# A change to a kernel

A Trainium2 kernel in raw Bass. Each change is traced through the code before it is run; then its result is given, and at the end why.

## The inputs

From the reference program:

~~~python
kernel_name = 'mk_vit_tower_d1_tok_img768_r4_baa32f'
~~~

The reference program's inputs, by name, type and shape:

~~~text
x: float32 [128, 3, 64, 64]
L0_tok_W: float32 [192, 768]
L0_tok_b: float32 [192]
L0_attn_W_attn: float32 [192, 576]
L0_attn_b_attn: float32 [576]
L0_attn_W_proj: float32 [192, 192]
L0_attn_b_proj: float32 [192]
L0_ffn_norm_scale: float32 [192]
L0_ffn_gate_w: float32 [16, 192]
L0_ffn_gate_b: float32 [16]
L0_ffn_mlp1_w: float32 [16, 768, 192]
L0_ffn_mlp1_b: float32 [16, 768]
L0_ffn_mlp2_w: float32 [16, 192, 384]
L0_ffn_mlp2_b: float32 [16, 192]
~~~

## The kernel

This version passes the check below. Parts that the changes do not touch are left out, as marked.

~~~python
import math
from contextlib import ExitStack
import numpy as np
import concourse.bass as bass
from concourse import mybir
ALU = mybir.AluOpType
ACT = mybir.ActivationFunctionType
AX_X = mybir.AxisListType.X
F32 = mybir.dt.float32
BF16 = mybir.dt.bfloat16
I32 = mybir.dt.int32
U32 = mybir.dt.uint32
P = 128
TOKENS = 2048
TILES = TOKENS // P
# ... lines 16 to 97 left out
def build(nc, x, consts, w_tok, b_tok, w_qkv, b_qkv, w_proj, nscale, w_gate, b_gate,
          w1, b1, w2, b2, out):
    routed = nc.dram_tensor("routed_rows", (SPARE + P, ROW), F32, kind="Internal").ap()
    with ExitStack() as ctx:
# ... lines 102 to 228 left out
        names = ("embedded h0_ready stats1_ready mv1_ready ve1_ready rstd1_ready xn_ready xn_turned xnT_ready "
                 "qk_done v_done rope_c_ready rope_s_ready qk_ready v_ready q_turned k_turned qT_ready k_spread_ready scores_done "
                 "half_s_ready sc1_ready rmax_ready sc2_ready prob_ready rsum_ready rinv_done rinv_ready p_pair_ready pT_ready "
                 "p_spread_ready pv_done yT_ready proj_done h1_ready stats2_ready mv2_ready "
# ... lines 233 to 288 left out
        def slots_of(pair, n):
            if pair is None:
# ... lines 291 to 373 left out
        def _(pe):
            mm, turn = nc.tensor.matmul, nc.tensor.transpose
            def bank_free(*owed):
                for name, count in owed:
                    wait(pe, s[name], count)
# ... lines 379 to 416 left out
            def project(t):
                pe.wait_ge(s["yT_ready"], t + 1)
                for c in range(YCH):
                    last = mm(ps_p, yT[:, c, :], wproj_sb[:, c, :], start=(c == 0), stop=(c == YCH - 1))
                last.then_inc(s["proj_done"], 1)
# ... lines 422 to 473 left out
                first_whole(j, buf, True, (0,))
            def first_end(j, buf):
                pe.wait_ge(r["rT_ready"], 4)
                first_whole(j, buf, True, (1,))
                first_rest(j, buf, False).then_inc(r["first_done"], 1)
            def second_layer(j, buf, expert):
                pe.wait_ge(r["act_ready"], j + 1)
                wait(pe, r["y_out_ready"], j - 1)
                for c in range(ICH):
                    last = mm(ps_yo[buf % 2], act_sb[buf % 4][:, c, :],
                              w2_sb[:, bass.ds(expert, 1), c, :].rearrange("p a f -> p (a f)"),
                              start=(c == 0), stop=(c == ICH - 1))
                last.then_inc(r["experts_done"], 1)
            def expert_of(j):
                return pe.value_load(table_i[0:1, 0, bass.ds(j, 1)], min_val=0, max_val=EXPERTS - 1)
            def turn_early(pair):
                for j in (2 * pair, 2 * pair + 1):
                    pe.wait_ge(rows_in[j], 16)
                    for c in range(2):
                        a = c * (DIM - P)
                        last = turn(ps_rT_early[j % 4][:, c, :], rows[j][:, a:a + P], ident)
                    last.then_inc(r["rows_turned"], 1)
            def second_early(j):
                second_layer(j, j, expert_of(j))
            pe.wait_ge(wtok_in, 16)
            def drain_ranks(t):
                bank_free(("place_ready", t), ("rope_s_ready", TILES))
                rank(t)
            def drain_weights(t):
                bank_free(("combT_ready", t), ("tT_ready", t + 2) if t < TILES - 3 else ("sc1_ready", TILES))
                turn_weights(t)
            def drain_project(t):
                bank_free(("h1_ready", t), ("v_ready", TILES))
                project(t)
            def drain_turn(t):
                bank_free(("tT_ready", t), ("xnT_ready", TILES), ("combT_ready", min(t - 1, TILES - 3)))
                turn_halves(t, ps_tT, packet[t % PACKETS], "t_row_ready", "t_turned")
            def drain_gate(t):
                bank_free(("top_i_ready", t), ("qT_ready", TILES))
                gate(t)
            def drain_bias(t):
                bank_free(("base_full", t), ("h0_ready", TILES))
                if t >= TILES - 3:
                    bank_free(("tT_ready", t + 2))
                experts_bias(t)
            def drain_values(t):
                bank_free(("yT_ready", t), ("place_ready", TILES - 5))
                values(t, t % 2)
            def drain(n):
                last = TILES - 1
                if n == TILES + 1:
                    bank_free(("qT_ready", last), ("top_i_ready", last - 3))
                    turn_halves(last, ps_qT, qk[:, 0:DIM], "qk_ready", "q_turned")
                    bank_free(("k_spread_ready", last))
                    turn_halves(last, ps_kT, qk[:, DIM:2 * DIM], "qk_ready", "k_turned")
# ... lines 529 to 566 stand in the diff
                    return drain(n)
                par = n % 2
                if 1 < n < FILLING:
                    bank_free(("h0_ready", n))
                    embed(n, par, 16 * (n // 2 + 1))
                if tile(1) is not None:
                    bank_free(("xnT_ready", seen(1, 1)), ("tT_ready", seen(5, 1)))
                    turn_halves(tile(1), ps_xT, xn, "xn_ready", "xn_turned")
                if tile(2) is not None:
                    bank_free(("qT_ready", seen(2, 1)), ("top_i_ready", seen(5, 1)))
                    turn_halves(tile(2), ps_qT, qk[:, 0:DIM], "qk_ready", "q_turned")
                    bank_free(("k_spread_ready", seen(2, 1)))
                    turn_halves(tile(2), ps_kT, qk[:, DIM:2 * DIM], "qk_ready", "k_turned")
                if tile(5) is not None:
                    bank_free(("tT_ready", seen(5, 1)), ("xnT_ready", seen(1)))
# ... lines 582 to 590 stand in the diff
                if tile(6) is not None:
                    bank_free(("place_ready", seen(6, 1)), ("yT_ready", seen(3, 1)))
                    if tile(6) >= TILES - 2:
                        bank_free(("h1_ready", TILES))
                    rank(tile(6))
                    if tile(6) == TILES - 1:
                        mm(ps_cnt_late, ones_bf[:], chosen[:], start=True, stop=False)
                        mm(ps_cnt_late, ones_bf[:], chosen_before[:], start=False, stop=True).then_inc(counted, 1)
                    bank_free(("combT_ready", seen(6, 1)), ("sc1_ready", seen(2, 1)))
                    turn_weights(tile(6))
                if tile(4) is not None:
                    bank_free(("h1_ready", seen(4, 1)), ("v_ready", seen(1, 1)))
                    project(tile(4))
                if tile(0) is not None and n >= FILLING:
                    t = tile(0)
                    bank_free(("h0_ready", seen(0, 1)), ("base_full", seen(6, 1)))
                    embed(t, par, 16 * (t // 2 + 1))
                if n == 0:
                    embed(0, 0, 16)
                    bank_free(("h0_ready", 1))
                    embed(1, 1, 16)
                    pe.wait_ge(consts_in, 16)
                    pe.wait_ge(wqkv_in, 32)
                    pe.wait_ge(setup_pool, 3)
                    pe.wait_ge(setup_act, 2)
                if n == 2:
                    pe.wait_ge(wsmall_in, 16 * 6)
                    pe.wait_ge(setup_dve, 3)
# ... lines 619 to 624 stand in the diff
                if tile(6) is not None:
                    bank_free(("base_full", seen(6, 1)), ("h0_ready", seen(0)))
                    if tile(6) >= TILES - 3:
                        bank_free(("tT_ready", seen(5)))
                    if tile(6) == TILES - 1:
                        first_end(0, 0)
                        bank_free(("top_i_ready", TILES))
                        first_layer(1, 1, False)
                    experts_bias(tile(6))
                if tile(1) is not None:
                    bank_free(("v_ready", seen(1, 1)), ("h1_ready", seen(4)))
                    v_product(tile(1))
                if tile(3) is not None:
                    bank_free(("yT_ready", seen(3, 1)), ("place_ready", seen(6)))
                    values(tile(3), (n - 3) % 2)
                if n == TILES + 4:
                    bank_free(("place_ready", TILES - 2), ("base_full", TILES - 3))
                    first_begin(0, 0)
            unrolled(STAGES, TILES, step)
            first_layer(2, 2, True)
            first_layer(3, 3, False)
            pe.wait_ge(s["combT_ready"], TILES)
            pe.wait_ge(table_step, TABLE_STEPS)
            for i, a in enumerate((0, 1, 2, 10)):
                mm(ps_tab[:, i * FINAL:(i + 1) * FINAL], of_tile[0:FINAL, a:a + 1], ident[0:FINAL, 0:FINAL],
                   start=True, stop=True)
            mm(ps_valid, of_tile[0:FINAL, 3:4].to_broadcast([FINAL, P]), ident[0:FINAL, 0:FINAL],
               start=True, stop=True).then_inc(table_turned, 1)
            pe.wait_ge(s["base_full"], TILES)
            second_early(0)
            pe.wait_ge(r["rT_ready"], 2)
            turn_early(2)
            first_layer(4, 4, True)
            pe.wait_ge(table_ready, 1)
            pe.wait_ge(pad_to_ready, 1)
            second_early(1)
            first_layer(5, 5, False)
            for j in range(2, EARLY):
                second_early(j)
            pe.wait_ge(s["row_i_ready"], TILES)
            for j in (EARLY, EARLY + 1):
                turn_rows(j, j, 16)
            def r_step(pair, seen, n):
                for i, (j, buf) in enumerate(slots_of(pair(1), n - 1)):
                    first_layer(j, buf, i == 0)
                if isinstance(pair(2), int) and pair(2) < EARLY_PAIRS:
                    experts = []
                else:
                    experts = [expert_of(j) for j, buf in slots_of(pair(2), n - 2)]
                for j, buf in slots_of(pair(0), n):
                    turn_rows(j, buf, 16 * (j // NX + 1) if isinstance(j, int) else (j - buf) * (16 // NX) + 16)
                for (j, buf), expert in zip(slots_of(pair(2), n - 2), experts):
                    second_layer(j, buf, expert)
            pipeline(pe, R_STAGES, R_PAIRS, r_step, NX // 2, SLOTS // 2, EARLY_PAIRS + 1)
        @block.scalar
        def _(act):
            def copy(dst, src):
                return nc.scalar.activation(dst, src, ACT.Copy)
            for tile_T in (xnT, tT):
                act.wait_ge(setup_pool, 1)
                copy(tile_T[HALF:HALF + 1, 1, :], ones_bf[HALF:HALF + 1, :]).then_inc(setup_act, 1)
            def move(t, dst, src, done, free, ready):
                act.wait_ge(s[done], t + 1)
                wait(act, s[free], t)
                copy(dst, src).then_inc(s[ready], 1)
            def spread_keys(t):
                act.wait_ge(s["k_turned"], t + 1)
                wait(act, s["scores_done"], t)
                for h in range(HH):
                    last = nc.scalar.activation(
                        k_spread[:, :, :, h], ps_kT.rearrange("p c (j i k) -> p c j i k", j=PAIRS, i=2),
                        ACT.Copy, scale=const("head", HALF)[:, h:h + 1])
                last.then_inc(s["k_spread_ready"], 1)
            def spread_probs(t):
                act.wait_ge(s["pT_ready"], t + 1)
                wait(act, s["pv_done"], t)
                for j in range(PAIRS):
                    a = j * GROUP
                    last = copy(p_spread[a:a + GROUP, :, a:a + GROUP], pT[a:a + GROUP])
                last.then_inc(s["p_spread_ready"], 1)
            def gate(j, buf):
                b = buf % 2
                act.wait_ge(r["first_done"], j + 1)
                wait(act, r["act_ready"], j - 1)
                for c in range(ICH):
                    a = c * P
                    last = nc.scalar.activation(gate_act[b][:, a:a + P], ps_glu[b][:, a:a + P], ACT.Silu,
                                                bias=weights_of(j, buf)[:, GLU_B + c:GLU_B + c + 1], scale=ALPHA)
                last.then_inc(r["gate_ready"], 1)
            def copy_w1(j, buf, expert):
                over = j - 2 if isinstance(j, int) and j < EARLY else j - 1
                wait(act, r["first_done"], over)
                wait(act, r["gate_ready"], over)
                wait(act, r["lin_ready"], over)
                copy(weights_of(j, buf)[:], w1_sb[:, bass.ds(expert, 1), :].rearrange("p a f -> p (a f)")
                     ).then_inc(r["w1_ready"], 1)
            def turned_rows(j, buf):
                act.wait_ge(r["rows_turned"], j + 1)
                copy(rT[buf % 2][:], ps_rT[buf % 2]).then_inc(r["rT_ready"], 1)
            def note_weight(j, buf, expert):
                wait(act, r["y_out_ready"], j - NX + 1)
                nc.scalar.activation(row_w[:, buf:buf + 1], rows[buf][:, bass.ds(expert + W_AT, 1)], ACT.Copy,
                                     scale=1.0 / ALPHA).then_inc(r["noted"], 1)
            def expert_of(j):
                return act.value_load(table_i[0:1, 0, bass.ds(j, 1)], min_val=0, max_val=EXPERTS - 1)
            early = {}
            def turned_early(pair):
                for j in (2 * pair, 2 * pair + 1):
# ... lines 733 to 744 stand in the diff
                    move(tile(2), qT[:], ps_qT, "q_turned", "scores_done", "qT_ready")
                    t = tile(2)
                    act.wait_ge(s["v_done"], t + 1)
                    wait(act, s["pv_done"], t - 1)
                    copy(v_sb[:, t % 2, 0:DIM], ps_v).then_inc(s["v_ready"], 1)
                last = TILES - 1
                def turn_t():
                    if tile(5) is not None:
                        move(tile(5), tT[0:HALF], ps_tT, "t_turned", "gated", "tT_ready")
                def turn_y(t):
                    move(t, yT[:], ps_yT, "pv_done", "proj_done", "yT_ready")
                def turn_comb():
                    if tile(6) is not None:
                        move(tile(6), combT[:], turned_weights_of(tile(6)), "comb_turned", "b2_done", "combT_ready")
                if n <= TILES:
                    turn_t()
                    if tile(4) is not None:
                        turn_y(tile(4))
                    if tile(2) is not None:
                        spread_keys(tile(2))
                    turn_comb()
                    if tile(3) is not None:
# ... lines 767 to 790 stand in the diff
                    act.wait_ge(s["gain_ready"], t + 1)
                    wait(act, s["t_row_ready"], t)
                    nc.scalar.activation(normed[:], h1[:], ACT.Identity, bias=shift[:, 0:1], scale=roots[:, 0:1]
# ... lines 794 to 799 stand in the diff
                    act.wait_ge(experts_in, 16 * LOADS_E * EXPERTS)
                    for j in range(2):
                        early[j] = expert_of(j)
                        copy_w1(j, j, early[j])
                if tile(5) is not None:
                    t = tile(5)
                    act.wait_ge(s["top_d_ready"], t + 1)
                    wait(act, s["top_w_ready"], t)
                    nc.scalar.activation(top_e[:], top_d[:], ACT.Exp, accum_out=esum[:]).then_inc(s["top_e_ready"], 1)
# ... lines 809 to 814 stand in the diff
            unrolled(STAGES, TILES, step)
            gate(0, 0)
            copy_w1(3, 3, early[3])
            gate(1, 1)
            copy_w1(4, 4, early[4])
            gate(2, 2)
            copy_w1(5, 5, early[5])
            turned_early(2)
            gate(3, 3)
            for j in range(EARLY):
                note_weight(j, j, early[j])
            gate(4, 4)
            gate(5, 5)
            act.wait_ge(table_ready, 1)
            new = [(j, j) for j in (EARLY, EARLY + 1)]
            experts = [expert_of(j) for j, buf in new]
            for at, e in zip(new, experts):
                copy_w1(*at, e)
            for at in new:
                turned_rows(*at)
            for at, e in zip(new, experts):
                note_weight(*at, e)
            def r_step(pair, seen, n):
                new, old = slots_of(pair(0), n), slots_of(pair(1), n - 1)
                experts = [act.value_load(table_i[0:1, 0, bass.ds(j, 1)], min_val=0, max_val=EXPERTS - 1)
                           for j, buf in new]
                for at in old[0:1]:
                    gate(*at)
                for at, e in list(zip(new, experts))[0:1 if old else 2]:
                    copy_w1(*at, e)
                for at in new:
                    turned_rows(*at)
                for at in old[1:2]:
                    gate(*at)
                if old:
                    for at, e in list(zip(new, experts))[1:2]:
                        copy_w1(*at, e)
                for at, e in zip(new, experts):
                    note_weight(*at, e)
            pipeline(act, R_STAGES, R_PAIRS, r_step, NX // 2, SLOTS // 2, EARLY_PAIRS + 1)
        @block.vector
        def _(dve):
            V = nc.vector
            V.memset(chosen_before[:], 0.0).then_inc(s["chosen_before_ready"], 1)
            dve.wait_ge(setup_pool, 3)
            dve.wait_ge(consts_in, 16)
            V.tensor_copy(before_bf[:], const("before")).then_inc(setup_dve, 1)
            V.tensor_copy(head_i[:], const("heads"))
            V.tensor_copy(token_i[:], const("token")).then_inc(setup_dve, 1)
            pke = [P, TOPK, EXPERTS]
            phk = [P, HEADS, SEQ]
            def h0_of(t):
                return h0[:, bass.ds(t, 1), :].rearrange("p a d -> p (a d)")
            def scale_norm():
                dve.wait_ge(wsmall_in, 16 * 6)
# ... lines 870 to 904 left out
            def score_first(t):
# ... lines 906 to 910 left out
            def score_second(t):
# ... lines 912 to 915 left out
            def score_max(t):
                dve.wait_ge(s["sc1_ready"], t + 1)
                V.tensor_reduce(rmax[:], sc1[:], AX_X, ALU.max).then_inc(s["rmax_ready"], 1)
            def score_minus_max(t):
# ... lines 920 to 923 left out
            def prob_sum(t):
                dve.wait_ge(s["prob_ready"], t + 1)
                V.tensor_reduce(rsum[:], prob[:], AX_X, ALU.add).then_inc(s["rsum_ready"], 1)
            def prob_inverse(t):
                dve.wait_ge(s["rsum_ready"], t + 1)
                V.reciprocal(rinv[:], rsum[:]).then_inc(s["rinv_done"], 1)
            def prob_inverse_own(t):
                dve.wait_ge(s["rinv_done"], t + 1)
                wait(dve, s["p_pair_ready"], 2 * t)
                V.tensor_tensor(rinv_own[:], rinv[:].unsqueeze(1).to_broadcast([P, 2, HEADS]),
                                const("odd").unsqueeze(2).to_broadcast([P, 2, HEADS]), ALU.mult
                                ).then_inc(s["rinv_ready"], 1)
            def normalise(t):
                dve.wait_ge(s["rinv_ready"], t + 1)
                for i in range(2):
                    V.tensor_tensor(p_pair[:, :, i], prob[:], rinv_own[:, i].unsqueeze(2).to_broadcast(phk), ALU.mult
                                    ).then_inc(s["p_pair_ready"], 1)
            def turn_probs(t):
                dve.wait_ge(s["p_pair_ready"], 2 * (t + 1))
                wait(dve, s["p_spread_ready"], t)
                V.transpose(pT[:].rearrange("p h q -> p (h q)"), p_pair[:].rearrange("p h i k -> p (h i k)")
                            ).then_inc(s["pT_ready"], 1)
            def attn_add(t):
                dve.wait_ge(s["proj_done"], t + 1)
                wait(dve, s["base_ready"], t)
                wait(dve, s["normed_ready"], t)
                V.tensor_tensor(h1[:], ps_p, h0_of(t), ALU.add).then_inc(s["h1_ready"], 1)
            def attn_stats(t):
                dve.wait_ge(s["h1_ready"], t + 1)
                alone(dve)
                V.bn_stats(stats2[:], h1[:]).then_inc(s["stats2_ready"], 1)
            def attn_aggr(t):
                dve.wait_ge(s["stats2_ready"], t + 1)
                alone(dve)
                V.bn_aggr(mv2[:], stats2[:]).then_inc(s["mv2_ready"], 1)
            def norm2(t):
                dve.wait_ge(s["normed_ready"], t + 1)
                wait(dve, scattered[t % PACKETS], rows_out(t, t % PACKETS))
                V.tensor_tensor(packet[t % PACKETS][:, 0:DIM], normed[:], nscale_bc[:], ALU.mult
                                ).then_inc(s["t_row_ready"], 1)
# ... lines 964 to 999 left out
                V.tensor_copy(packet[t % PACKETS][:, ID_AT:ID_AT + 1].bitcast(I32), token_i[:, t:t + 1]
                              ).then_inc(s["token_ready"], 1)
            def place_all(t):
                dve.wait_ge(s["ranked"], t + 1)
                if isinstance(t, int) and t == TILES - 1:
                    dve.wait_ge(counted, 1)
                V.tensor_tensor(place[:], ranks_of(t), const("region"), ALU.add).then_inc(s["place_ready"], 1)
                V.tensor_tensor(chosen_before[:], chosen_before[:], chosen[:], ALU.add
                                ).then_inc(s["chosen_before_ready"], 1)
            def place_chosen(t):
                dve.wait_ge(s["place_ready"], t + 1)
                V.tensor_tensor(onehot_r[:], onehot[:], place[:].unsqueeze(1).to_broadcast(pke), ALU.mult
                                ).then_inc(s["onehot_r_ready"], 1)
            def place_sum(t):
                buf = t % PACKETS
                dve.wait_ge(s["onehot_r_ready"], t + 1)
                wait(dve, scattered[buf], rows_out(t, buf))
                with nc.allow_low_precision("row numbers are whole"):
                    V.tensor_reduce(row_i[buf][:], onehot_r[:], AX_X, ALU.add).then_inc(s["row_i_ready"], 1)
            def add_bias(t):
                dve.wait_ge(s["b2_done"], t + 1)
                dve.wait_ge(s["base_ready"], t + 1)
                bt = base[:, bass.ds(t, 1), :].rearrange("p a d -> p (a d)")
                V.tensor_tensor(bt, bt, bias_of(t), ALU.add).then_inc(s["base_full"], 1)
            def linear(j, buf):
                b = buf % 2
                dve.wait_ge(r["first_done"], j + 1)
                wait(dve, r["act_ready"], j - 1)
                V.tensor_tensor(lin[b].rearrange("p (c t) -> p c t", c=ICH),
                                ps_lin[b][:, 0:INNER].rearrange("p (c t) -> p c t", c=ICH),
                                weights_of(j, buf)[:, LIN_B:LIN_B + ICH].unsqueeze(2).to_broadcast([P, ICH, P]), ALU.add
                                ).then_inc(r["lin_ready"], 1)
                dve.wait_ge(r["lin_ready"], j + 1)
                V.tensor_scalar(lin[b], lin[b], 1.0 + LIMIT, 1.0 - LIMIT, ALU.min, ALU.max
                                ).then_inc(r["clip_ready"], 1)
            def product(j, buf):
                b = buf % 2
                dve.wait_ge(r["clip_ready"], j + 1)
                dve.wait_ge(r["gate_ready"], j + 1)
                wait(dve, r["experts_done"], j - 3)
                V.scalar_tensor_tensor(act_sb[buf % 4].rearrange("p c t -> p (c t)"), gate_act[b], SILU_LIMIT, lin[b],
                                       ALU.min, ALU.mult).then_inc(r["act_ready"], 1)
            def weigh(j, buf):
                dve.wait_ge(r["experts_done"], j + 1)
                wait(dve, added[buf % ADDS], owed_to(j - NY, buf))
                dve.wait_ge(r["noted"], j + 1)
                V.scalar_tensor_tensor(row_to[:, buf % NY:buf % NY + 1], rows[buf][:, ID_AT:ID_AT + 1].bitcast(I32),
                                       float(TOKENS - 1), pad_to[:, bass.ds(j, 1)], ALU.min, ALU.max
                                       ).then_inc(r["row_to_ready"], 1)
                V.tensor_scalar(y_out[buf % NY], ps_yo[buf % 2], row_w[:, buf:buf + 1], None, ALU.mult
                                ).then_inc(r["y_out_ready"], 1)
            early_made = [0]
            def etab(needs, op, *args):
                if needs:
                    dve.wait_ge(early_step, needs)
# ... lines 1055 to 1065 stand in the diff
                etab(3, V.tensor_scalar, fjump[:], full[:], -float(P), float(REGION), ALU.mult, ALU.add)
                etab(4, V.tensor_scalar, fpassed[:], fend[:], const("tile_e"), None, ALU.is_le)
                etab(4, V.tensor_scalar, fends_at[:], fend[:], const("next_e"), None, ALU.is_equal)
                etab(4, V.tensor_scalar, capped[:, 1:EXPERTS + 1], fend[:], float(EARLY), float(P), ALU.min, ALU.mult)
                assert early_made[0] == EARLY_SOON
            def early_table():
                etab(6, V.tensor_tensor, fjumped[:], fpassed[:], fjump[:], ALU.mult)
                etab(6, V.tensor_reduce, e_column[4], fpassed[:], AX_X, ALU.add)
                etab(7, V.tensor_reduce, e_column[7], fends_at[:], AX_X, ALU.max)
                etab(8, V.tensor_tensor, taken[:, 0:EXPERTS], capped[:, 1:EXPERTS + 1], capped[:, 0:EXPERTS], ALU.subtract)
                etab(9, V.tensor_reduce, e_column[5], fjumped[:], AX_X, ALU.add)
                etab(10, V.tensor_scalar, e_column[0], e_column[4], float(EXPERTS - 1), None, ALU.min)
                etab(11, V.scalar_tensor_tensor, e_column[2], e_column[7], 16.0, const("owed_e"), ALU.mult, ALU.add)
                etab(13, V.tensor_tensor, e_column[1], e_column[5], const("spot_e"), ALU.add)
                etab(15, V.tensor_scalar, e_column[3], e_column[2], -16.0, None, ALU.add)
                etab(14, V.tensor_copy, pad_to[:, 0:EARLY], zero_row[:, 0:EARLY])
                assert early_made[0] == EARLY_STEPS
            def early_done():
                dve.wait_ge(early_turned, 1)
                V.tensor_copy(table_i[:, :, 0:EARLY], ps_etab.rearrange("p (a j) -> p a j", a=4)).then_inc(early_ready, 1)
            def first_biases():
                dve.wait_ge(b1_turned, 1)
                dve.wait_ge(experts_in, 16 * LOADS_E * EXPERTS)
                b1_now = ps_b1.rearrange("p (e g c) -> p e g c", e=EXPERTS, g=2)
                V.tensor_scalar(w1_sb[:, :, GLU_B:GLU_B + ICH], b1_now[:, :, 0], ALPHA, None, ALU.mult).then_inc(setup_dve, 1)
                V.tensor_scalar(w1_sb[:, :, LIN_B:LIN_B + ICH], b1_now[:, :, 1], 1.0, None, ALU.add).then_inc(setup_dve, 1)
            def step(tile, seen, n):
# ... lines 1093 to 1116 stand in the diff
                    at(6, place_chosen)
# ... lines 1118 to 1140 stand in the diff
                at(5, top_max)
# ... lines 1142 to 1154 stand in the diff
                    at(6, add_bias)
            unrolled(STAGES, TILES, step)
            made = [0]
            def tab(needs, op, *args):
                if needs:
                    dve.wait_ge(table_step, needs)
                op(*args).then_inc(table_step, 1)
                made[0] += 1
            column = [of_tile[:, i:i + 1] for i in range(11)]
            pee = [P, EXPERTS, EXPERTS]
            linear(0, 0)
            dve.wait_ge(counted, 1)
            tab(0, V.scalar_tensor_tensor, cnt_i[:], ps_cnt_late, float(P - 1), taken[:, 0:EXPERTS], ALU.add, ALU.subtract)
            tab(0, V.tensor_tensor, cnt[:, 0:EXPERTS], ps_cnt_late, taken[:, 0:EXPERTS], ALU.subtract)
            tab(1, V.tensor_scalar, cnt_i2[:], cnt_i[:], P.bit_length() - 1, None, ALU.logical_shift_right)
            tab(2, V.tensor_tensor, key[:], cnt[:, 0:EXPERTS], const("tie"), ALU.add)
            tab(3, V.tensor_copy, ntile[:], cnt_i2[:])
            tab(4, V.tensor_tensor, above, key[:].unsqueeze(1).to_broadcast(pee), key[:].unsqueeze(2).to_broadcast(pee), ALU.is_ge)
            tab(6, V.tensor_tensor, above_n, above, ntile[:].unsqueeze(1).to_broadcast(pee), ALU.mult)
            tab(7, V.tensor_reduce, tend[:], above_n, AX_X, ALU.add)
            tab(8, V.tensor_tensor, first[:], tend[:], ntile[:], ALU.subtract)
            tab(8, V.tensor_scalar, passed[:], tend[:], const("tile"), None, ALU.is_le)
            tab(8, V.tensor_scalar, ends_at[:], tend[:], const("next"), None, ALU.is_equal)
            tab(9, V.tensor_scalar, begun[:], first[:], const("tile"), None, ALU.is_le)
            tab(9, V.tensor_scalar, inside[:], first[:], -float(P), const("past"), ALU.mult, ALU.subtract)
            tab(12, V.tensor_tensor, mine[:], begun[:], passed[:], ALU.subtract)
            tab(13, V.scalar_tensor_tensor, at_row[:], inside[:], -float(P), const("region"), ALU.add, ALU.add)
            tab(13, V.tensor_tensor, left[:], cnt[:, 0:EXPERTS], inside[:], ALU.subtract)
            linear(1, 1)
            product(0, 0)
            tab(15, V.tensor_tensor, at_row[:], at_row[:], taken[:, 0:EXPERTS], ALU.add)
            tab(17, V.tensor_tensor, at_mine[:], at_row[:], mine[:], ALU.mult)
            tab(17, V.tensor_tensor, lefts[:], left[:], mine[:], ALU.mult)
            tab(17, V.tensor_tensor, numbers[:], const("expert"), mine[:], ALU.mult)
            tab(11, V.tensor_reduce, column[7], ends_at[:], AX_X, ALU.max)
            tab(14, V.tensor_reduce, column[5], mine[:], AX_X, ALU.add)
            tab(18, V.tensor_reduce, column[4], at_mine[:], AX_X, ALU.add)
            tab(19, V.tensor_reduce, column[3], lefts[:], AX_X, ALU.add)
            tab(20, V.tensor_reduce, column[0], numbers[:], AX_X, ALU.add)
            tab(22, V.scalar_tensor_tensor, column[9], column[5], 0.5, column[7], ALU.is_lt, ALU.max)
            tab(24, V.scalar_tensor_tensor, column[1], column[3], float(P), column[4], ALU.min, ALU.add)
            tab(26, V.scalar_tensor_tensor, column[2], column[9], 16.0, const("owed"), ALU.mult, ALU.add)
            tab(28, V.tensor_scalar, column[10], column[2], -16.0, None, ALU.add)
            assert made[0] == TABLE_STEPS
            add_bias(TILES - 1)
            product(1, 1)
            dve.wait_ge(table_turned, 1)
            V.tensor_copy(table_i[:, :, EARLY:SLOTS], ps_tab.rearrange("p (a j) -> p a j", a=4)).then_inc(table_ready, 1)
            V.tensor_scalar(pad_to[:, EARLY:SLOTS], ps_valid, const("row"), const("pad"), ALU.is_lt, ALU.mult
                            ).then_inc(pad_to_ready, 1)
            linear(2, 2)
            product(2, 2)
            linear(3, 3)
            weigh(0, 0)
            product(3, 3)
# ... lines 1210 to 1226 left out
        def _(pool):
# ... lines 1228 to 1277 left out
            def normalise(t):
                pool.wait_ge(s["rinv_ready"], t + 1)
                wait(pool, s["pT_ready"], t)
                for i in range(2):
                    G.tensor_tensor(p_pair[:, :, i], prob[:], rinv_own[:, i].unsqueeze(2).to_broadcast(
                        [P, HEADS, SEQ]), ALU.mult).then_inc(s["p_pair_ready"], 1)
            def step(tile, seen, n):
                late, now = n - STAGES, n - STAGES + 1
                drained = n > TILES + 2
                if tile(3) is not None and n < TILES:
                    normalise(tile(3))
                if 0 <= late and not drained:
                    scatter(late, 2, TOPK)
                if tile(4) is not None:
                    attn_roots(tile(4))
                if tile(0) is not None:
# ... lines 1294 to 1307 left out
            def r_step(tile, seen, n):
                if tile(2) is not None:
# ... lines 1310 to 1375 left out
~~~

## The check

Each version is built for the chip and then run in the instruction-level simulator with its race detector on. The run must end, and the outputs must be finite and agree with the reference within bounds. A version can fail by a data race, a semaphore race, a deadlock, NaN or inf, wrong values, a read of memory that it has not written, or a refusal by the build. The simulator fills memory that was never written with NaN and refuses most reads of bytes that still belong to an earlier tile.

## Change 1, to the kernel above

~~~diff
--- before.py
+++ after.py
@@ -529,38 +529,38 @@
                     drain_turn(last - 3)
                     drain_ranks(last - 4)
                     drain_project(last - 2)
-                    drain_gate(last - 3)
                     drain_weights(last - 4)
                     bank_free(("sc1_ready", last), ("combT_ready", last - 4))
                     scores(last)
+                    drain_gate(last - 3)
                     pe.wait_ge(early_step, 1)
                     drain_values(last - 1)
                     drain_bias(last - 4)
                 elif n == TILES + 2:
+                    drain_project(last - 1)
                     drain_turn(last - 2)
                     drain_ranks(last - 3)
-                    drain_project(last - 1)
                     bank_free(("k_spread_ready", TILES))
                     turn(ps_b1, b1_sb[:], ident[0:2 * ICH * EXPERTS, 0:2 * ICH * EXPERTS]).then_inc(b1_turned, 1)
+                    drain_values(last)
+                    drain_weights(last - 3)
                     pe.wait_ge(early_step, EARLY_STEPS)
                     for i in range(4):
                         turned = mm(ps_etab[:, i * EARLY:(i + 1) * EARLY], of_early[0:EARLY, i:i + 1],
                                     ident[0:EARLY, 0:EARLY], start=True, stop=True)
                     turned.then_inc(early_turned, 1)
-                    drain_values(last)
-                    drain_weights(last - 3)
                     drain_project(last)
                     drain_gate(last - 2)
                     drain_bias(last - 3)
                 else:
                     drain_turn(last - 1)
+                    drain_gate(last - 1)
                     drain_ranks(last - 2)
                     drain_weights(last - 2)
                     pe.wait_ge(early_ready, 1)
                     pe.wait_ge(setup_dve, 5)
                     pe.wait_ge(experts_in, 16 * LOADS_E * EXPERTS)
                     turn_early(0)
-                    drain_gate(last - 1)
                     drain_bias(last - 2)
             def step(tile, seen, n):
                 if TILES < n < TILES + 4:
@@ -582,9 +582,6 @@
                     if tile(5) == TILES - 1:
                         bank_free(("base_full", TILES - 2), ("combT_ready", TILES - 3))
                     turn_halves(tile(5), ps_tT, packet[tile(5) % PACKETS], "t_row_ready", "t_turned")
-                    if tile(5) == TILES - 1:
-                        bank_free(("yT_ready", TILES))
-                        turn_early(1)
                 if tile(1) is not None:
                     bank_free(("rope_s_ready", seen(1, 1)))
                     qk_product(tile(1))
@@ -619,6 +616,9 @@
                 if tile(5) is not None:
                     bank_free(("top_i_ready", seen(5, 1)), ("qT_ready", seen(2)))
                     gate(tile(5))
+                    if tile(5) == TILES - 1:
+                        bank_free(("yT_ready", TILES))
+                        turn_early(1)
                 if tile(2) is not None:
                     bank_free(("sc1_ready", seen(2, 1)), ("combT_ready", seen(6)))
                     scores(tile(2))
@@ -733,12 +733,13 @@
                     act.wait_ge(r["rows_turned"], 2 * pair + 2)
                     copy(rows_of(j, j), ps_rT_early[j % 4]).then_inc(r["rT_ready"], 1)
             def step(tile, seen, n):
-                if tile(3) is not None:
-                    t = tile(3)
+                def raise_scores(t):
                     act.wait_ge(s["sc2_ready"], t + 1)
                     wait(act, s["p_pair_ready"], 2 * t)
                     wait(act, s["rsum_ready"], t)
                     nc.scalar.activation(prob[:], sc2[:], ACT.Exp).then_inc(s["prob_ready"], 1)
+                if tile(3) is not None and n != TILES + 2:
+                    raise_scores(tile(3))
                 if tile(1) is not None:
                     move(tile(1), xnT[0:HALF], ps_xT, "xn_turned", "v_done", "xnT_ready")
                 if tile(2) is not None:
@@ -767,24 +768,19 @@
                         spread_probs(tile(3))
                 elif n == TILES + 1:
                     turn_y(last - 2)
+                    spread_keys(last)
                     turn_t()
-                    spread_keys(last)
                     spread_probs(last - 1)
                     turn_comb()
+                    raise_scores(last)
+                    turn_y(last - 1)
                 elif n == TILES + 2:
-                    turn_y(last - 1)
                     turn_t()
-                    spread_probs(last)
                     turn_y(last)
-                    turn_comb()
                 else:
                     turn_t()
-                    turn_comb()
-                    if n == TILES + 4:
-                        act.wait_ge(s["proj_done"], TILES)
-                        turned_early(1)
-                        early[2] = expert_of(2)
-                        copy_w1(2, 2, early[2])
+                    if n >= TILES + 4:
+                        turn_comb()
                 if tile(4) is not None:
                     t = tile(4)
                     act.wait_ge(s["shift_ready"], t + 1)
@@ -794,6 +790,10 @@
                                          ).then_inc(s["normed_ready"], 1)
                     nc.scalar.activation(h0[:, t, :], h1[:], ACT.Identity, bias=shift[:, 1:2], scale=gain[:]
                                          ).then_inc(s["base_ready"], 1)
+                if n == TILES + 1:
+                    spread_probs(last)
+                if n in (TILES + 2, TILES + 3):
+                    turn_comb()
                 if n == TILES + 2:
                     act.wait_ge(early_ready, 1)
                     act.wait_ge(setup_dve, 5)
@@ -809,6 +809,10 @@
                 if n == TILES + 3:
                     turned_early(0)
                 if n == TILES + 4:
+                    act.wait_ge(s["proj_done"], TILES)
+                    turned_early(1)
+                    early[2] = expert_of(2)
+                    copy_w1(2, 2, early[2])
                     nc.scalar.activation(spare_w[:], spare_w[:], ACT.Silu)
                     for j in range(3, EARLY):
                         early[j] = expert_of(j)
@@ -1055,11 +1059,12 @@
                 op(*args).then_inc(early_step, 1)
                 early_made[0] += 1
             e_column = [of_early[:, i:i + 1] for i in range(8)]
-            def early_counts():
+            def early_read():
                 dve.wait_ge(early_counted, 1)
                 dve.wait_ge(s["ranked"], EARLY_TILES + 2)
                 dve.wait_ge(s["yT_ready"], TILES - 2)
                 etab(0, V.tensor_scalar, full_i[:], ps_full, 0.0, None, ALU.add)
+            def early_counts():
                 etab(1, V.tensor_scalar, full_i2[:], full_i[:], P.bit_length() - 1, None, ALU.logical_shift_right)
                 etab(2, V.tensor_copy, full[:], full_i2[:])
                 etab(3, V.tensor_tensor_scan, fend[:], ones_f[:], full[:], 0.0, ALU.mult, ALU.add)
@@ -1093,24 +1098,52 @@
                 def at(stage, work, *buf):
                     if tile(stage) is not None:
                         work(tile(stage), *buf)
+                def attend(t):
+                    attn_add(t)
+                    attn_stats(t)
+                    attn_aggr(t)
+                def finish_probs(t):
+                    prob_sum(t)
+                    prob_inverse(t)
+                    prob_inverse_own(t)
+                    normalise(t)
+                    turn_probs(t)
                 if n < FILLING:
                     at(0, embed_add)
                     at(0, embed_stats)
                     at(0, embed_aggr)
+                if n == TILES + 2:
+                    attend(TILES - 2)
                 at(6, mark_experts)
                 at(6, choose_experts)
-                at(3, prob_sum)
+                if n != TILES + 2:
+                    at(3, prob_sum)
                 at(6, top_weights)
-                at(3, prob_inverse)
-                at(3, prob_inverse_own)
+                if n != TILES + 2:
+                    at(3, prob_inverse)
+                    at(3, prob_inverse_own)
                 at(6, weigh_experts)
-                if n >= TILES:
+                if n in (TILES, TILES + 1):
                     at(3, normalise)
                 at(6, combine)
                 at(6, note_token)
                 at(1, rope_products)
-                at(3, turn_probs)
+                if n != TILES + 2:
+                    at(3, turn_probs)
                 if n == TILES + 1:
+                    early_read()
+                    at(6, place_all)
+                    attend(TILES - 3)
+                    at(2, score_first)
+                    at(2, score_second)
+                    at(2, score_max)
+                    at(2, score_minus_max)
+                    at(6, place_chosen)
+                    at(6, place_sum)
+                    finish_probs(TILES - 1)
+                if n == TILES + 3:
+                    norm2(TILES - 1)
+                if n == TILES + 2:
                     early_counts()
                 if n > TILES + 1:
                     at(6, place_all)
@@ -1118,23 +1151,20 @@
                     at(6, place_sum)
                 if n == TILES + 2:
                     early_table()
-                if n < TILES + 3:
+                if n <= TILES:
                     at(4, attn_add)
                     at(4, attn_stats)
-                    if n < TILES + 2:
-                        at(6, place_all)
+                    at(6, place_all)
                     at(4, attn_aggr)
                 at(1, rope_add)
-                if n < TILES + 2:
+                if n <= TILES:
                     at(6, place_chosen)
                     at(6, place_sum)
                 if n == TILES + 2:
                     early_done()
                     first_biases()
                     at(4, norm2)
-                    attn_add(TILES - 1)
-                    attn_stats(TILES - 1)
-                    attn_aggr(TILES - 1)
+                    attend(TILES - 1)
                 if n >= FILLING:
                     at(0, embed_add)
                     at(0, embed_stats)
@@ -1142,13 +1172,15 @@
                 if n >= FILLING:
                     at(0, embed_aggr)
                 at(5, top_index)
-                at(2, score_first)
-                at(2, score_second)
-                at(2, score_max)
-                if n != TILES + 2:
+                if n <= TILES:
+                    at(2, score_first)
+                    at(2, score_second)
+                    at(2, score_max)
+                if n <= TILES + 1:
                     at(4, norm2)
                 at(0, norm)
-                at(2, score_minus_max)
+                if n <= TILES:
+                    at(2, score_minus_max)
                 if n == 1:
                     scale_norm()
                 if n < TILES + STAGES - 2:
~~~

### Trace

1. Hunks in order. Stage stems show tile(k) = n−k, TILES = 16, and tile(6) reaches 15 at n = 21.
   - PE drain: `drain_gate(12)` goes after `scores(15)`; at n=18 `drain_project(14)` goes first and `drain_values(15)`, `drain_weights(12)` go before the `ps_etab` products; at n=19 `drain_gate(14)` goes up.
   - PE step: `turn_early(1)` moves from after turn 15 to after gate 15 (n=20).
   - ACT top: `prob` for tile 15 becomes `raise_scores`, skipped at n=18.
   - ACT n=17..19: `turn_y(14)`, `raise_scores(15)` and `spread_probs(15)` move to n=17; `turn_comb` at n=18 and 19 moves behind `normed`.
   - ACT n=20: `turned_early(1)` and `copy_w1(2)` move after the `top_e` Exp.
   - DVE: `early_read` is split from `early_counts`; attention, score and probability work is reordered at n=17 and 18; `norm2(15)` moves up at n=19.

2. Is each tile still handled exactly once on DVE? Scores: n≤16 gives tiles 0..14, and the n=17 block gives 15. Probabilities: `at(3, …)` gives 14 at n=17, `finish_probs(15)` follows, and n=18 is excluded. `attend`: 12 at n=16 by the general branch, 13 at n=17, 14 and 15 at n=18. Placement: n≤16, the n=17 block, then `n > TILES + 1`. `norm2`: 13 at n=17, 14 at n=18, 15 at n=19. Every count is complete.

3. The same on ACT. `turn_y`: 12 at n=16, 13 and 14 at n=17, 15 at n=18. `turn_comb`: 11 at n=17, 12 and 13 by `n in (TILES + 2, TILES + 3)`, 14 and 15 by `n >= TILES + 4`. `spread_probs`: 14 and 15 at n=17. `raise_scores`: 14 at the top, 15 later. None is lost or doubled, and `last`, `turn_t` and `turn_y` are defined before use.

4. n=17, can the engines cross-wait? ACT goes `raise_scores(14)`, qT, v, `turn_y(13)`, `spread_keys(15)`, `turn_t(12)`, `spread_probs(14)`, `turn_comb(11)`, `raise_scores(15)`, `turn_y(14)`, normed 13, `spread_probs(15)`, Exp 12. PE goes q/k turn 15, turn 12, rank 11, project 13, weights 11, scores 15, gate 12, `early_step` 1, values 14, bias 11.
   PE project 13 needs `yT_ready` 14, which is `turn_y(13)`; its `pv_done` 14 came at n=16. Weights 11 needs `tT_ready` 13: `turn_t(12)` waits `t_turned` 13 (turn 12, issued earlier) and `gated` 12 (gate 11, n=16). Scores 15 needs qT and keys, both already in ACT's order.

5. DVE n=17: `prob_sum(14)` through `turn_probs(14)` need only `raise_scores(14)`. `early_read` wants `yT_ready` 14 and `ranked`; rank 11 precedes PE's `early_step` wait, and that wait ordering is as before. `attend(13)` wants `proj_done` 14 and `base_ready` 13, the latter from n=16. The score work follows PE scores 15, which does not wait on `early_step`. `finish_probs(15)` wants `prob_ready` 16. ACT's `raise_scores(15)` wants `sc2_ready` 16, `p_pair_ready` 30 and `rsum_ready` 15, all issued earlier on DVE. Before it, `turn_comb(11)` needs weights 11, whose `combine(11)` precedes this on DVE. The loop is acyclic.

6. Are `prob`, `p_pair`, `pT` and `p_spread` overwritten too soon with two tiles in one step? `prob` is held by `p_pair_ready` 30, after both normalise products of tile 14. `prob_inverse_own(15)` waits 30 also. `turn_probs(15)` waits `p_spread_ready` 15, so `pT` has been read. `spread_probs(15)` waits `pv_done` 15, met by values 14. `p_pair` is rewritten after `turn_probs(14)` on the same queue; the Trainium skill on the Vector engine puts a pipeline drain between operations, and the `p_spread_ready` wait comes later. The write trails the read by many instructions, including `raise_scores` behind `spread_probs(14)`, which itself waited `pT_ready` 15: a semaphore chain through `prob_ready` 16 covers it.

7. `turn_y(14)` overwrites `yT`: `proj_done` 14 holds it. Values 14 writes the bank that `early_read` guards by `yT_ready`; PE still has `pe.wait_ge(early_step, 1)` first, and `early_read` makes increment 1. The etab numbering is unchanged because `early_read` precedes `early_counts`.

8. n=18. PE project 14 wants `yT_ready` 15 (n=17) and `h1_ready` 14. DVE `attend(14)` then gets `proj_done` 15 and `base_ready` 14 (ACT n=17). Rank 12 has `place_ready` 12. Values 15 wants `p_spread_ready` 16, given at n=17. Weights 12 wants `tT_ready` 14: `turn_t(13)` needs `gated` 13 from gate 12, done at n=17. `combine(12)` precedes `early_counts` on DVE. So `early_step` reaches EARLY_STEPS with no help from the later PE work.
   ACT `turn_y(15)` wants `pv_done` 16, before PE's early wait. Normed 14 needs `mv2_ready` 15, given at the start of n=18. `turn_comb(12)` follows, then `early_ready`, which needs `early_done`. Project 15, `attend(15)` and bias 12 all have their givers ahead.

9. Do values 15 or weights 12 now conflict with `ps_etab`? The allocation is left out. In the passing order they followed those products with no wait for DVE's read in `early_done`, so sharing a bank would already have collided. The move leaves the etab products next to ACT reads of yT and comb, which must therefore be other banks. The Trainium skill on PSUM puts collisions at bank × quadrant, so distinct banks close this.

10. n=19. DVE `norm2(15)` wants `normed_ready` 16. ACT: `turn_t(14)` needs turn 14 (`t_row_ready` 15, `combT_ready` 13 from n=18) and `gated` 14 from n=18. Normed 15 needs `attend(15)` and pool's `attn_roots(15)`, the first printed work there after a skipped scatter. Its packet wait is on an earlier tile's scatter; steady state lags scatter three tiles, so tile 12 at the latest, whose `row_i_ready` 13 came at n=18. Pool lines 1294-1307 are left out. `turn_comb(13)` then feeds bias 13, and `combine(13)` on DVE is ahead of `norm2(15)`. Gate 14 gets `tT_ready` 15 and `top_i_ready` 14.

11. n=20. `turn_early(1)` now follows rank 14, weights 14 and gate 15. Sharing a bank with those would already have let them overwrite unread rows in the old order, as none waits `rT_ready`. `("yT_ready", TILES)` moves along with it. ACT's Exp 15 waits `top_d_ready` 16, needing gate 15, which precedes `turn_early(1)` and no longer needs its copies. `turned_early(1)` keeps `proj_done` 16 ahead, and the `rT_ready` order 2 then 4 stays. `first_end` at n=21 finds 4. Bias 15 gets `turn_comb(15)`.

12. Weighing: no cycle or unguarded overwrite appears. The riskiest access is tile 15's `prob` write at n=17, closed by `wait(act, s["p_pair_ready"], 2 * t)`. What remains open is unseen bank layout, `alone` and pool code around `norm2(15)`. The forecast is a pass.

Verdict before the run: it passes the check (chance of passing: 82 in 100).

### Result

The version passed the check. It also gave the right result on a Trainium2 chip.

## Why change 1 passed

A near version deadlocked:

~~~text
DeadlockException: Deadlock detected!
simulate(): machine quiescent with 9 timeline(s) still parked — deadlock:
  The program has branches, so an instruction said to be still to come may never run.
  Core 0: PE is stuck at I-2713 (Matmult, kernel.py:428): combT_ready (Sem174) is 15 and must be >= 16. Everything found on this core that adds to it has run; ACT I-6028 (Activation, kernel.py:682) is the last in program order.
  Core 0: DVE is stuck at I-9188 (EventSemaphore, just before kernel.py:1027): b2_done (Sem175) is 15 and must be >= 16. PE I-2713 (Matmult, kernel.py:428) would add 1, but PE is stuck at it.
[cut]
~~~

From that version to this one:

~~~diff
--- before.py
+++ after.py
@@ -780,5 +780,5 @@
                 else:
                     turn_t()
-                    if n == TILES + 4:
+                    if n >= TILES + 4:
                         turn_comb()
                 if tile(4) is not None:
~~~

The place that could most easily have broken is the split of `turn_comb()` in the scalar engine's last steps. The old `else` branch ran it on every step from n=19. Now the late call covers only `if n in (TILES + 2, TILES + 3):`, tiles 12 and 13. The `else` branch must supply n=20 and n=21, tiles 14 and 15, and `if n >= TILES + 4:` does.

The near version had `if n == TILES + 4:` there. At n=21, `tile(6)` is 15 and no branch copies `combT`, so 15 of the 16 increments exist. The message prints this: `combT_ready` "is 15 and must be >= 16", and everything that adds to it has run. The stuck PE matmul lies in left-out lines; it is likely that of `experts_bias(15)`, as it would add the sixteenth `b2_done`. The vector engine is parked on `b2_done` 16, which fits `add_bias(TILES - 1)`.

The deciding rule comes from the code: `wait_ge` passes only once enough increments have been made, so each tile needs one `turn_comb`. The message confirms the missing one. The simulator pass and the chip result are separate runs, both right. The near version on a chip: not run.

The trace in hindsight. The forecast was right. Step 3 decided it, counting `turn_comb` as "14 and 15 by `n >= TILES + 4`", and step 11 tied it to its user: "Bias 15 gets `turn_comb(15)`". The near version breaks exactly that count.

No step's conclusion is false. Step 6 cites its page loosely: the Trainium skill on the Vector engine also says that an operation that is not held starts before the drain ends, so it is the chain through `prob_ready` 16 that orders the `p_pair` write.

Steps 9 and 11 inferred separate banks from the old order, with the allocation left out. Step 10 guessed that scatter lags three tiles; STAGES, PACKETS and the scatter code are not printed. Step 5 rested on `EARLY_TILES + 2` without its value. The pass shows no deadlock or race from these in this version, and the chip's result was right; neither shows the bank layout or the guessed values themselves.

To carry over. When a per-tile call that increments a semaphore is split over several step conditions, list every step to the pipeline's last and check that each tile gets exactly one call, the final tile included.
